# Two-layer conditioned transformer block with attention, gated experts and an MLP

A Trainium2 kernel in raw Bass, and a series of changes to it. Each change is traced through the code, then its result is given.

Every engine walks the same Python list `SCHED`, unrolled at build time, and emits its own part of each stage. The tensor engine fills PSUM banks in two rings of three: score, projection and second-MLP products go to `S_BANKS`, which the vector engine reads and releases through `s_free`, while the `turn` and row-maximum transposes, qkv, first-MLP and exponent inputs go to `T_BANKS`, which the scalar engine reads and releases through `t_free`. `S_AT` and `T_AT` give the running bank count before each stage, so a wait on `s_full`, `t_full`, `s_free` or `t_free` names a position in the schedule. Queries and keys are split into bfloat16 parts, stored to `qk_dram` by the sync queue and loaded back into `Qs` and `Ks`. The negated row maxima travel through `mpart` and `mT` into two extra rows of `Qs`, and slower vector work is queued as generators in `beside`, stepped by `advance()` and drained by `finish()`.

## The inputs

The reference program's inputs, by name, type and shape:

~~~text
x: float32 [2, 512, 144]
cond_1152: float32 [2, 144]
L0_cond_w_adaln: float32 [144, 864]
L0_cond_b_adaln: float32 [864]
L0_cond_w_qkv: float32 [144, 432]
L0_cond_b_qkv: float32 [432]
L0_cond_w_proj: float32 [144, 144]
L0_cond_b_proj: float32 [144]
L0_cond_w_gate: float32 [144, 4]
L0_cond_w1: float32 [4, 144, 576]
L0_cond_b1: float32 [4, 576]
L0_cond_w2: float32 [4, 576, 144]
L0_cond_b2: float32 [4, 144]
L1_cond_w_qkv: float32 [144, 432]
L1_cond_b_qkv: float32 [432]
L1_cond_w_proj: float32 [144, 144]
L1_cond_b_proj: float32 [144]
L1_cond_w_fc1: float32 [144, 576]
L1_cond_b_fc1: float32 [576]
L1_cond_w_fc2: float32 [576, 144]
L1_cond_b_fc2: float32 [144]
L1_cond_w_ada: float32 [144, 864]
L1_cond_b_ada: float32 [864]
~~~

## The kernel

This version passes the check below. Parts that the changes do not touch are left out, as marked.

~~~python
from contextlib import ExitStack
import concourse.bass as bass
from concourse import mybir
F32 = mybir.dt.float32
BF16 = mybir.dt.bfloat16
I32 = mybir.dt.int32
ALU = mybir.AluOpType
ACT = mybir.ActivationFunctionType
AX = mybir.AxisListType
P = 128
B, N, C = 2, 512, 144
NT = N // P
NH, HD = 16, 9
CR = C - P
E, HID = 4, 4 * C
CH = E * HID // P
E2 = E // 2
CHH = CH // 2
CH1 = -(-HID // P)
QKV = 3 + NT // 2
L = 2
EPS = 1e-6
SCALE = HD ** -0.5
PARTS = 3
PAIRS = PARTS * PARTS * HD
MROW = PAIRS
MPARTS = 2
SROWS = MROW + MPARTS
G = 4
HG = NH // G
UNIT_LEAD = 6
OW = 32
STACK = {0: ((0, 2), (16, 1), (32, 0)), 1: ((49, 1), (65, 0)), 2: ((82, 0),)}
BIAS_ROWS = (48, 81, 98)
ROWS = 99
MASK1, MASK2 = 49, 82
WCOLS = {}
_at = 0
for _name, _n in (("qkv0", 3 * C), ("proj0", C), ("gate", E), ("w1", E * HID),
                  ("qkv1", 3 * C), ("proj1", C), ("fc1", HID)):
    WCOLS[_name] = (_at, _n)
    _at += _n
WN = _at
def schedule():
    s = [("ada", 0, 0), ("ln", 0, 0), ("ada", 0, 1), ("ada", 0, 2), ("turn", 0, 0, "a"), ("ada", 1, 0),
         ("ln", 0, 1), ("qkv", 0, 0, 0, 3), ("early", 0), ("qkv", 0, 0, 3, QKV), ("emax", 0, 0), ("early", 1),
         ("emax", 0, 1), ("turn", 0, 1, "a"), ("emax", 0, 2), ("ada", 1, 1), ("emax", 0, 3), ("mturn", 0), ("mturn", 1)]
    s += [("emax", 1, 0), ("ada", 1, 2)] + [("emax", 1, k) for k in range(1, NT)]
    for l in range(L):
        n0 = B * l
        after = {(4, 3): [("osplit", l, 0)], (5, 0): [("turn", l, 0, "a")], (5, 2): [("proj", l, 0), ("ln", l, 2)],
                 (7, 0): [("turn", l, 0, "b")]}
        if l == 0:
            after[7, 1] = [("gate", 0)]
            after[0, 0] = [("qkv", l, 1, 0, 1)]
            after[0, 1] = [("qkv", l, 1, 1, 2)]
            after[0, 2] = [("qkv", l, 1, 2, 3)]
            after[0, 3] = [("qkv", l, 1, 3, QKV)]
        else:
            after[0, 2] = [("turn", l, 1, "a")]
            after[0, 3] = [("qkv", l, 1, 0, 1)]
            after[1, 0] = [("qkv", l, 1, 1, 2)]
            after[1, 1] = [("qkv", l, 1, 2, 3)]
            after[1, 2] = [("qkv", l, 1, 3, QKV)]
        for g in range(B * HG):
            for k in range(NT):
                s += [("slot", n0, g, k)] + after.get((g, k), [])
        s += [("tail", n0, 0), ("tail", n0, 1), ("tail", n0, 2), ("osplit", l, 1)]
        if l == 0:
            s += [("fc1", 0, 0, 0, CHH), ("turn", 0, 1, "a"), ("ybias", 0), ("fc2", 0, 0, 0, 2), ("proj", 0, 1), ("ln", 0, 3),
                  ("fc2", 0, 0, 2, NT), ("fc1", 0, 1, 0, CHH), ("turn", 0, 1, "b"), ("fc2", 0, 1, 0, 2),
                  ("gate", 1), ("fc2", 0, 1, 2, NT)]
            s += [("ln", 1, 0), ("fc1", 1, 0, 0, CHH - 1), ("turn", 1, 0, "a"), ("ybias", 1), ("fc1", 1, 0, CHH - 1, CHH),
                  ("qkv", 1, 0, 0, QKV), ("fc2", 1, 0, 0, NT), ("fc1", 1, 1, 0, 5), ("max", B, 0),
                  ("fc1", 1, 1, 5, 7), ("max", B, 1), ("fc1", 1, 1, 7, CHH)]
            for j in range(NT):
                s += [("max", B, 2 + j), ("fc2", 1, 1, j, j + 1)]
            s += [("ln", 1, 1)]
        else:
            s += [("mlp1", 0, 0, 0, 1), ("turn", 1, 1, "a"), ("proj", 1, 1), ("ln", 1, 3), ("mlp1", 0, 0, 1, CH1),
                  ("mlp2", 0), ("turn", 1, 1, "b"), ("mlp1", 1, 0, 0, CH1), ("mlp2", 1)]
    return s
SCHED = schedule()
LATE0, LATE1 = 10, 6
PIECES = (((0, G), (G, 2 * G), (2 * G, NH)), tuple((h, h + G) for h in range(0, NH, G)))
PIECES_AT = (((1, 1), (1, 3), (2, 1), (2, 3)), ((1, 3), (2, 0), (2, 2), (3, 0)))
EARLY = 6
LATE_FROM = 7
def pieces_after(stage):
    if stage[0] == "qkv" and stage[2] == 0 and stage[3] == 0:
        return [(B * stage[1], piece) for piece in range(len(PIECES[0]))]
    if stage[0] == "slot" and stage[2:] in PIECES_AT[stage[1] // B]:
        return [(stage[1] + 1, PIECES_AT[stage[1] // B].index(stage[2:]))]
    return []
def unit_of(stage):
    u = stage[2] if stage[0] == "max" else NT * stage[2] + stage[3] + UNIT_LEAD if stage[0] == "slot" else None
    return u if u is not None and u < B * NH else None
def tiles_of(stage):
    return stage[3:5] if stage[0] == "max" and len(stage) > 3 else (0, NT)
def turns_pair(stage):
    if stage[0] == "mturn":
        return stage[1]
    if stage[0] not in ("max", "slot") or tiles_of(stage)[1] < NT:
        return None
    u = stage[2] if stage[0] == "max" else NT * stage[2] + stage[3] + UNIT_LEAD
    return (NH * stage[1] + u) // 2 - 1 if u % 2 == 0 and 2 <= u <= B * NH else None
M_ACT = 12
def m_landed(pair):
    return pair % 4, 16 * ((pair if pair < M_ACT else pair - M_ACT) // 4 + 1)
def finishes(stage):
    if stage[0] == "slot" and stage[2]:
        return stage[2] - 1, stage[3]
    if stage[0] == "tail":
        return B * HG - 1, stage[2]
    return None, None
def early_heads(group):
    return range(G * group, min(G * (group + 1), EARLY))
def banks_used(stage):
# ... lines 119 to 149 left out
S_AT, T_AT = [0], [0]
# ... lines 151 to 154 left out
WHERE = {}
for _i, _stage in enumerate(SCHED):
    WHERE[_stage] = _i
PAIR_STAGE = [i for i, stage in enumerate(SCHED) if turns_pair(stage) is not None]
def pair_turned(pair):
    return T_AT[PAIR_STAGE[pair] + 1]
def tile_used(i):
    _, l, b, buf = SCHED[i]
    if buf == "b":
        return max(j for j, s in enumerate(SCHED)
                   if j > i and (s[:2] == ("fc1" if l == 0 else "mlp1", b)))
    first = min(j for j, s in enumerate(SCHED) if j > i and s[0] in ("qkv", "proj"))
    return max(j for j, s in enumerate(SCHED) if s[:3] == SCHED[first][:3])
BACK_STAGE = [i for i, stage in enumerate(SCHED) if finishes(stage)[1] == 2]
def turned_back(gn):
    return S_AT[BACK_STAGE[gn] + 1]
def scores_ended(n):
    n0, b = n - n % B, n % B
    return T_AT[WHERE[("slot", n0, HG * (b + 1) - 1, NT - 1)]] + G
def hidden_parts(e):
    lo, parts = (e % E2) * HID, []
    while lo < (e % E2 + 1) * HID:
        hi = min((lo // P + 1) * P, (e % E2 + 1) * HID)
        parts.append((lo // P, lo % P, lo % P + hi - lo))
        lo = hi
    return parts
def added_before(i):
    same = [j for j in range(i) if SCHED[j][0] == "fc2" and SCHED[j][1] == SCHED[i][1] and
            SCHED[j][3] < SCHED[i][4] and SCHED[i][3] < SCHED[j][4]]
    return same[-1] + 1 if same else i
def turned_at(i):
    kind, b = SCHED[i][0], SCHED[i][2 if SCHED[i][0] in ("qkv", "proj") else 1]
    buf = "a" if kind in ("qkv", "proj") else "b"
    return T_AT[max(j for j in range(i) if SCHED[j][0] == "turn" and SCHED[j][2:] == (b, buf)) + 1]
def hidden_made(i, c):
    for j in range(i - 1, -1, -1):
        if SCHED[j][0] in ("fc1", "mlp1") and SCHED[j][3] <= c < SCHED[j][4]:
            return T_AT[j] + c - SCHED[j][3] + 1
def build(nc, t, out):
    ctx = ExitStack()
    with ctx:
        def sb(name, shape, dt=F32):
            return ctx.enter_context(nc.sbuf_tensor(name, shape, dt))
        def sem(name):
            return ctx.enter_context(nc.semaphore(name))
        banks = [ctx.enter_context(nc.psum_tensor(f"bank{i}", [P, 512], F32)) for i in range(8)]
        S_BANKS, T_BANKS, O_BANKS = banks[0:3], banks[3:6], banks[6:8]
        NS, NTB = len(S_BANKS), len(T_BANKS)
        qk_dram = nc.dram_tensor("qk_parts", (B * L, 2, PARTS, HD * NH, N), BF16, kind="Internal").ap()
        mod_dram = nc.dram_tensor("modulation", (L, 3, B, 2, C), F32, kind="Internal").ap()
# ... lines 205 to 318 left out
        def _(sp):
            def row(v):
                return v.rearrange("(a n) -> a n", a=1)
# ... lines 322 to 350 left out
            for i, stage in enumerate(SCHED):
                if stage[0] == "qkv":
# ... lines 353 to 356 left out
                    for c, w, r, rows, lo in ((0, 0, 0, main, 0), (1, 1, 0, main, 0),
                                              (2, 0, 0, NH, main), (2, 1, NH, NH, main)):
                        if not first <= c < last:
                            continue
                        sp.wait_ge(qk_split, 3 * n + c + 1)
                        sp.dma_start(parts[w, :, lo:lo + rows, :].rearrange("i r n -> r i n"),
                                     qkp[n][r:r + rows, c, :, :]).then_inc(qk_out[n], 16)
                for n, piece in pieces_after(stage):
                    b, parts = n % B, qk_dram[n]
                    sp.wait_ge(qk_out[n], 4 * 16)
                    if n >= B:
                        sp.wait_ge(t_full, scores_ended(n - B))
                    lo, hi = PIECES[b][piece]
                    cols, done = slice(lo * N, hi * N), qk_in[n][piece]
                    src = parts[1].rearrange("j (d h) n -> d j (h n)", h=NH)[:, :, cols]
                    for i_ in range(PARTS):
                        r = HD * PARTS * i_
                        sp.dma_start(Ks[b][r:r + HD * PARTS, lo:hi, :], src).then_inc(done, 16)
                    src = parts[0].rearrange("i (d h) n -> (i d) (h n)", h=NH)[:, cols]
                    for j in range(PARTS):
                        sp.dma_start(Qs[b][j:PAIRS:PARTS, lo:hi, :], src).then_inc(done, 16)
                if stage[0] == "ada" and stage[1:] != (0, 0):
                    _, l, part = stage
                    sp.wait_ge(t_free, T_AT[i + 1])
                    sp.dma_start(mod_dram[l, part], mod_row[l, part]).then_inc(mod_out, 16)
                if stage == ("emax", 1, NT - 1):
                    sp.wait_ge(mod_out, 16 * (3 * L - 1))
                if stage[0] == "slot" and NT * stage[2] + stage[3] >= LATE_FROM and late:
                    done, place, source = late.pop(0)
                    sp.dma_start(place, source).then_inc(done, 16)
        @block.gpsimd
        def _(pool):
            G_ = nc.gpsimd
            sources = {"qkv0": ("L0_cond_w_qkv", "L0_cond_b_qkv"), "proj0": ("L0_cond_w_proj", "L0_cond_b_proj"),
                       "gate": ("L0_cond_w_gate", None), "w1": ("L0_cond_w1", "L0_cond_b1"),
                       "qkv1": ("L1_cond_w_qkv", "L1_cond_b_qkv"), "proj1": ("L1_cond_w_proj", "L1_cond_b_proj"),
                       "fc1": ("L1_cond_w_fc1", "L1_cond_b_fc1")}
            def load_raw(name):
                done = ld_raw[name != "qkv0"]
                w, bias = sources[name]
# ... lines 397 to 410 left out
            step = [0]
            def link(ins):
                step[0] += 1
                ins.then_inc(pool_step, 1)
                pool.wait_ge(pool_step, step[0])
            def split_weights(a, n):
                raw, stk = wraw[:, a:a + n], wstk[:, a:a + n]
                link(G_.tensor_copy(stk, raw))
                link(G_.tensor_scalar(stk, stk, mask1[0:ROWS, 0:1], 0.0, ALU.mult, ALU.add))
                link(G_.tensor_tensor(raw, raw, stk, ALU.add))
                link(G_.tensor_copy(stk, raw))
                link(G_.tensor_scalar(stk, stk, mask2[0:ROWS, 0:1], 0.0, ALU.mult, ALU.add))
                return G_.tensor_tensor(stk, raw, stk, ALU.add)
# ... lines 424 to 446 left out
                    load_raw(name)
            pool.wait_ge(ld_raw[1], 16 * (5 * 3 + 3 * E + 5 * 3))
            for name, last in (("proj0", "gate"), ("w1", "w1"), ("qkv1", "fc1")):
                a, end = WCOLS[name][0], sum(WCOLS[last])
                for at in range(a, end, HID):
                    done = split_weights(at, min(HID, end - at))
                done.then_inc(w_split, 1)
            for i, stage in enumerate(SCHED):
                pair = turns_pair(stage)
                if pair is not None and pair >= M_ACT:
                    n, h = 2 * pair // NH, 2 * pair % NH
                    pool.wait_ge(t_free, T_AT[i + 1])
                    if n >= B:
                        pool.wait_ge(t_full, scores_ended(n - B))
                    pool.dma_start(Qs[n % B][MROW:SROWS, h:h + 2, :], mT[:, pair % 2, :]).then_inc(m_pool[pair % 4], 16)
        @block.vector
        def _(dve):
            V = nc.vector
            step = [0]
            def signal(ins):
                step[0] += 1
                ins.then_inc(dve_step, 1)
                return step[0]
            def link(ins):
                dve.wait_ge(dve_step, signal(ins))
            def take(at):
                dve.wait_ge(s_full, at + 1)
                return S_BANKS[at % NS]
            turn_stages = [i for i, stage in enumerate(SCHED) if stage[0] == "turn"]
            prepared = [0]
            def natural_free():
                if prepared[0]:
                    dve.wait_ge(t_full, T_AT[turn_stages[prepared[0] - 1] + 1])
                prepared[0] += 1
            def split_stack(src):
# ... lines 482 to 498 left out
            def heads_innermost(l):
                a = WCOLS[f"qkv{l}"][0]
                for src, dst in ((wqkv[l][:, :], wqk[l][:, :]), (wstk[:, a:a + 3 * C], wqk_stk[l][:, :])):
                    for w in range(2):
                        ins = V.tensor_copy(dst[:, w * P:(w + 1) * P].rearrange("p (d h) -> p d h", h=NH),
                                      src[:, w * C:(w + 1) * C].rearrange("p (h d) -> p d h", d=HD)[:, 0:HD - 1, :])
                    ins = V.tensor_copy(dst[:, 2 * P:2 * C], src[:, HD - 1:2 * C:HD])
                ins.then_inc(w_ready, 1)
            def heads_early():
                a = WCOLS["qkv0"][0]
                for src, dst in ((wqkv[0][:, :], wearly), (wstk[:, a:a + 3 * C], wearly_stk)):
                    for w in range(2):
                        ins = V.tensor_copy(dst[:, :, w, :].rearrange("p s (j r) -> p s j r", j=G)[:, :, :, 0:HD],
                                            src[:, w * C:w * C + 2 * G * HD]
                                            .rearrange("p (s j d) -> p s j d", j=G, d=HD))
                ins.then_inc(early_ready, 1)
# ... lines 515 to 528 left out
                def centre(tiles):
                    for k in tiles:
                        ins = V.scalar_tensor_tensor(hN[:, k, :], x[:, b, k, :], mv[:, b, k, 0:1],
                                                     mod[l][:, b, scale, :], ALU.subtract, ALU.mult)
                    return ins
# ... lines 534 to 564 left out
            def norm_end(l, b, shift):
                for k in range(NT):
                    ins = V.scalar_tensor_tensor(hN[:, k, :], hN[:, k, :], rs[:, b, k:k + 1], mod[l][:, b, shift, :],
                                                 ALU.mult, ALU.add)
                done = signal(ins)
                yield
                dve.wait_ge(dve_step, done)
                yield from split_stack(hN[:, :, P:C])
            def norm_again(l, b, shift, scale):
                natural_free()
                for k in range(NT):
                    ins = V.scalar_tensor_tensor(hN[:, k, :], x[:, b, k, :], mv[:, b, k, 0:1], mod[l][:, b, scale, :],
                                                 ALU.subtract, ALU.mult)
                done = signal(ins)
                yield
                dve.wait_ge(dve_step, done)
                yield from norm_end(l, b, shift)
            beside = []
            def advance():
                while beside:
                    if next(beside[0], "ended") != "ended":
                        return
                    beside.pop(0)
            def finish():
                while beside:
                    advance()
            def split_max_first(pair, s_at):
                if pair >= 2:
                    dve.wait_ge(t_full, pair_turned(pair - 2))
                dve.wait_ge(s_free, s_at)
                V.tensor_copy(mpart[:, pair % 2, 0, :], nmax[:, pair % 2, :]).then_inc(m_first, 1)
            def split_max_second(pair):
                dve.wait_ge(m_first, pair + 1)
                V.tensor_tensor(mpart[:, pair % 2, 1, :], nmax[:, pair % 2, :], mpart[:, pair % 2, 0, :],
                                ALU.subtract).then_inc(m_split, 1)
            def gate_rows(l, b, gate, tiles):
                return mod[l][:, b, gate, :].unsqueeze(1).to_broadcast([P, tiles, C])
            def split_chunk(n, c, copied):
                rows = (P, P, 2 * NH)[c]
                f, q = qkf[n][0:rows, c, :], qkp[n]
                dve.wait_ge(t_free, copied)
                done = signal(V.tensor_tensor(f, f, q[0:rows, c, 0, :], ALU.subtract))
                yield
                dve.wait_ge(dve_step, done)
                done = signal(V.tensor_copy(q[0:rows, c, 1, :], f))
                yield
                dve.wait_ge(dve_step, done)
                V.tensor_tensor(q[0:rows, c, 2, :], f, q[0:rows, c, 1, :], ALU.subtract).then_inc(qk_split, 1)
            def add_experts(b):
                done = signal(V.tensor_tensor(y[:, :, :], y[:, :, :], gate_rows(0, b, 5, NT), ALU.mult))
                yield
                dve.wait_ge(dve_step, done)
                done = signal(V.tensor_tensor(x[:, b], x[:, b], y[:, :, :], ALU.add))
                yield
                dve.wait_ge(dve_step, done)
            def add_mlp(b, read):
                dve.wait_ge(s_free, read)
                done = signal(V.tensor_tensor(y[:, :, :], y[:, :, :], gate_rows(1, b, 5, NT), ALU.mult))
                yield
                dve.wait_ge(dve_step, done)
                V.tensor_tensor(x[:, b], x[:, b], y[:, :, :], ALU.add).then_inc(x_ready, 1)
# ... lines 626 to 634 left out
            for i, stage in enumerate(SCHED):
# ... lines 636 to 671 left out
                elif kind == "emax":
                    _, group, k = stage
                    for h in early_heads(group):
                        bank = take(s_at + h - G * group)
                        V.tensor_reduce(nmax[:, h // 2 % 2, h % 2 * NT + k:h % 2 * NT + k + 1], bank[:, :], AX.X,
                                        ALU.max, negate=True).then_inc(s_free, 1)
                elif kind == "qkv":
                    _, l, b, first, last = stage
                    n = B * l + b
                    chunks = [c for c in range(3) if first <= c < last]
                    if b:
                        for c in chunks:
                            beside.append(split_chunk(n, c, T_AT[i] + c - first + 1))
                        continue
                    finish()
                    chunks = [split_chunk(n, c, T_AT[i] + c + 1) for c in chunks]
                    for part in range(PARTS):
                        for chunk in chunks:
                            next(chunk, None)
                elif kind == "osplit":
# ... lines 692 to 696 left out
                elif kind == "proj":
                    _, l, b = stage
                    dve.wait_ge(mod_in[l][1], 16)
                    for k in range(NT // 2):
                        bank = take(s_at + k)
                        V.tensor_tensor(attn[:, 2 * k:2 * k + 2, :],
                                        bank[:, 0:2 * C].rearrange("p (t c) -> p t c", t=2),
                                        gate_rows(l, b, 2, 2), ALU.mult).then_inc(s_free, 1)
                    dve.wait_ge(s_free, s_at + NT // 2)
                    link(V.tensor_tensor(x[:, b], x[:, b], attn[:, :, :], ALU.add))
                elif kind == "gate":
# ... lines 708 to 725 left out
                    link(V.reciprocal(gsum[:, :], gsum[:, :]))
                    V.tensor_tensor(cw[b][:, :, :], gex[:, :, :], gsum[:, :].unsqueeze(2).to_broadcast([P, NT, E]),
                                    ALU.mult).then_inc(cw_ready, 1)
                elif kind in ("fc1", "mlp1"):
                    finish()
                    if stage == ("fc1", 0, 1, 0, CHH):
                        dve.wait_ge(ld_w[1], 16 * LATE1)
                        dve.wait_ge(w_split, 4)
                        heads_innermost(1)
                elif kind == "ybias":
                    b = stage[1]
                    finish()
                    dve.wait_ge(cw_ready, b + 1)
                    dve.wait_ge(ld_w[0], 16 * LATE0)
                    for e in range(E):
                        for k in range(NT):
                            if e == 0:
                                ins = V.tensor_scalar(y[:, k, :], b2bc[:, 0, :], cw[b][:, k, 0:1], None, ALU.mult)
                            else:
                                ins = V.scalar_tensor_tensor(y[:, k, :], b2bc[:, e, :], cw[b][:, k, e:e + 1],
                                                             y[:, k, :], ALU.mult, ALU.add)
                        link(ins)
                elif kind == "fc2":
                    _, b, half, lo, hi = stage
                    dve.wait_ge(s_free, S_AT[added_before(i)])
                    for k in range(lo, hi):
                        for e2 in range(E2):
                            e, at = E2 * half + e2, s_at + E2 * (k - lo) + e2
                            bank = take(at)
                            if e2:
                                dve.wait_ge(s_free, at)
                            V.scalar_tensor_tensor(y[:, k, :], bank[:, 0:C], cw[b][:, k, e:e + 1], y[:, k, :],
                                                   ALU.mult, ALU.add).then_inc(s_free, 1)
                            for _ in range(3):
                                advance()
# ... lines 761 to 763 left out
                elif kind == "mlp2":
# ... lines 765 to 768 left out
                    for k in range(NT):
                        bank = take(s_at + k)
                        V.tensor_tensor(y[:, k, :], bank[:, 0:C], bfc2[:, :], ALU.add).then_inc(s_free, 1)
                        if b < B - 1:
                            for _ in range(4):
# ... lines 774 to 783 left out
                if u is not None:
                    pair, odd = (NH * stage[1] + u) // 2, u % 2
                    half = pair % 2
                    for k in range(*tiles_of(stage)):
                        bank = take(s_at + k - tiles_of(stage)[0])
                        V.tensor_reduce(nmax[:, half, odd * NT + k:odd * NT + k + 1], bank[:, :], AX.X, ALU.max,
                                        negate=True).then_inc(s_free, 1)
                        if k == 0 and not odd and u:
                            split_max_first(pair - 1, s_at)
                        elif k == 1 and not odd and u:
                            split_max_second(pair - 1)
                        else:
                            advance()
                            if u < B * NH // 2:
                                advance()
                                advance()
                if turns_pair(stage) is not None and u is None:
                    split_max_first(turns_pair(stage), s_at)
                    split_max_second(turns_pair(stage))
                g, k = finishes(stage)
                if k == 1 and kind == "tail":
                    gn = HG * stage[1] + g
                    dve.wait_ge(p_used, NT * (gn + 1))
                    dve.wait_ge(s_full, turned_back(gn - 2))
                    V.tensor_copy(oT[:, gn % 2, :], O_BANKS[gn % 2][:, :]).then_inc(o_copied, 1)
                if k == 2:
# ... lines 810 to 814 left out
                    V.tensor_tensor(dst, o[:, :, :, 0:HD], rec[:, :, :].unsqueeze(3).to_broadcast([P, NT, G, HD]),
                                    ALU.mult).then_inc(s_free, 1)
                    dve.wait_ge(s_free, at + 1)
        @block.scalar
        def _(act):
            A = nc.scalar
            last_use = {}
            def take(at):
                act.wait_ge(t_full, at + 1)
                return T_BANKS[at % NTB]
            act.dma_start(cT[:, :], t["cond_1152"][:, 0:P].rearrange("b c -> c b"),
                          allow_slow_non_contiguous=True).then_inc(ld_c, 16)
            act.dma_start(cTr[:, :], t["cond_1152"][:, P:C].rearrange("b c -> c b"),
                          allow_slow_non_contiguous=True).then_inc(ld_c, 16)
            act.wait_ge(ones_ready, 1)
            for b in range(B):
                act.dma_start(Ks[b][MROW:SROWS, :, :],
                              onesb.unsqueeze(1).to_broadcast([MPARTS, NH, N])).then_inc(ones_in, 16)
            for i, stage in enumerate(SCHED):
                kind, t_at = stage[0], T_AT[i]
                if kind == "ada":
                    _, l, part = stage
                    if stage[1:] == (0, 0):
                        act.wait_ge(ld_c, 32)
                        A.activation(ex[:, :], cT[:, :], ACT.Exp, scale=-1.0).then_inc(silu_exp, 1)
                        A.activation(exr[:, :], cTr[:, :], ACT.Exp, scale=-1.0).then_inc(silu_exp, 1)
# ... lines 841 to 864 left out
                elif kind == "qkv":
# ... lines 866 to 875 left out
                    for c in range(first, last):
# ... lines 877 to 884 left out
                        elif c == 3:
                            act.wait_ge(p_used, NT * HG * (n - 1))
                        k = c - 3
                        A.activation(Va[b][:, 2 * k:2 * k + 2, :, 0:HD],
                                     bank[:, 0:2 * C].rearrange("p (t h d) -> p t h d", t=2, d=HD),
                                     ACT.Copy).then_inc(t_free, 1)
                elif kind == "early":
                    for w in range(2):
                        bank = take(t_at + w)
                        A.activation(qk_early[stage[1]][:, w, :], bank[:, :], ACT.Copy).then_inc(t_free, 1)
                elif kind == "gate":
                    b = stage[1]
                    act.wait_ge(logit_ready, b + 1)
                    if b:
                        act.wait_ge(cw_ready, b)
                    A.activation(gex[:, :, :], lg[:, :, :], ACT.Exp).then_inc(gate_exp, 1)
                elif kind in ("fc1", "mlp1"):
                    lo, hi = stage[3:5]
                    prev = [j for j in range(i) if SCHED[j][0] in ("fc2", "mlp2")]
                    if prev and lo == 0:
                        act.wait_ge(s_full, S_AT[prev[-1] + 1])
                    if stage[:2] == ("mlp1", 0) and lo == 0:
                        act.wait_ge(qk_out[B * L - 1], 4 * 16)
                    if kind == "fc1" and stage[1:] == (0, 0, 0, CHH):
                        act.wait_ge(w_split, 4)
                    for c in range(lo, hi):
                        rows = P if kind == "fc1" else min(P, HID - c * P)
                        bank = take(t_at + c - lo)
                        A.activation(hmid[0:rows, c, :], bank[0:rows, :], ACT.Gelu_apprx_tanh).then_inc(t_free, 1)
                if kind == "slot":
                    _, n0, g, k = stage
                    done = NT * (HG * n0 + g) + k
                    if g == 0 and k == 0:
                        act.wait_ge(qk_out[n0], 4 * 16)
                    for j in range(G):
                        bank = take(t_at + j)
                        if done >= 2 and j == 0:
                            act.wait_ge(p_used, done - 1)
                        A.activation(probs[:, k % 2, j, :], bank[:, :], ACT.Exp, scale=SCALE).then_inc(t_free, 1)
                pair = turns_pair(stage)
                if pair is not None:
                    if pair >= 2:
                        at, count = m_landed(pair - 2)
                        act.wait_ge((m_in if pair - 2 < M_ACT else m_pool)[at], count)
                    bank = take(T_AT[i + 1] - 1)
                    A.activation(mT[:, pair % 2, :], bank[0:MPARTS * 2 * NT, 0:P // 2].bitcast(BF16), ACT.Copy)\
                        .then_inc(t_free, 1)
                    if pair < M_ACT:
                        n, h = 2 * pair // NH, 2 * pair % NH
                        act.wait_ge(t_free, T_AT[i + 1])
                        act.dma_start(Qs[n][MROW:SROWS, h:h + 2, :], mT[:, pair % 2, :]).then_inc(m_in[pair % 4], 16)
                g, k = finishes(stage)
                if k == 1 and kind == "slot":
                    gn = HG * stage[1] + g
                    act.wait_ge(p_used, NT * (gn + 1))
                    if gn >= 2:
                        act.wait_ge(s_full, turned_back(gn - 2))
                    A.activation(oT[:, gn % 2, :], O_BANKS[gn % 2][:, :], ACT.Copy).then_inc(o_copied, 1)
            for n, (b, tiles) in enumerate(((0, slice(0, NT)), (1, slice(0, NT // 2)), (1, slice(NT // 2, NT)))):
                act.wait_ge(x_ready, n + 1)
                act.dma_start(out[b].rearrange("(t p) c -> p t c", p=P)[:, tiles, :],
                              x[:, b, tiles, :]).then_inc(stored, 16)
            act.wait_ge(stored, 16 * 3)
        @block.tensor
        def _(pe):
            M = nc.tensor
            turns = [0]
            from_attention = set()
            def fill_s(at):
                if at >= NS:
                    pe.wait_ge(s_free, at - NS + 1)
                return S_BANKS[at % NS]
            def fill_t(at):
                if at >= NTB:
                    pe.wait_ge(t_free, at - NTB + 1)
                return T_BANKS[at % NTB]
            def stacked(name, lo, hi):
                a, _ = WCOLS[name]
                return wstk[:, a + lo:a + hi]
            def second(n0, g, k):
                gn = HG * n0 + g
                b, h0 = g // HG, G * (g % HG)
                if k == 0 and gn >= 2:
                    pe.wait_ge(o_copied, gn - 1)
                pe.wait_ge(t_free, T_AT[WHERE[("slot", n0, g, k)]] + G)
                for j in range(G):
                    ins = M.matmul(O_BANKS[gn % 2][OW * j:OW * (j + 1), :], Va[b][:, k, h0 + j, :],
                                   probs[:, k % 2, j, :], start=(k == 0), stop=(k == NT - 1), skip_group_check=True)
                ins.then_inc(p_used, 1)
            for i, stage in enumerate(SCHED):
# ... lines 975 to 1005 left out
                elif kind == "qkv":
                    _, l, b, first, last = stage
                    h, s = hT["a"][b], hS["a"][b]
                    turned = turned_at(i)
                    pe.wait_ge(t_free, turned - 1)
                    pe.wait_ge(w_ready, 1 + l)
                    pe.wait_ge(*((ld_qkv, 16) if l == 0 else (ld_w[1], 16 * LATE1)))
                    for c, lo, cols in ((0, 0, P), (1, P, P), (2, 2 * P, 2 * NH)):
                        if first <= c < last:
                            bank = fill_t(t_at + c - first)
                            M.matmul(bank[0:cols, :], wqk[l][:, lo:lo + cols], h[:, :], start=True, stop=False)
                            pe.wait_ge(t_free, turned)
                            M.matmul(bank[0:cols, :], wqk_stk[l][:, lo:lo + cols], s[:, :],
                                     start=False, stop=True).then_inc(t_full, 1)
                    for k2 in range(max(first - 3, 0), last - 3):
                        bank = fill_t(t_at + 3 + k2 - first)
                        for k in range(2):
                            at = slice((2 * k2 + k) * P, (2 * k2 + k + 1) * P)
                            M.matmul(bank[:, k * C:(k + 1) * C], h[:, at], wqkv[l][:, 2 * C:3 * C],
                                     start=True, stop=False)
                            ins = M.matmul(bank[:, k * C:(k + 1) * C], s[:, at], stacked(f"qkv{l}", 2 * C, 3 * C),
                                           start=False, stop=True)
                        ins.then_inc(t_full, 1)
                elif kind == "early":
                    pe.wait_ge(early_ready, 1)
                    pe.wait_ge(t_free, turned_at(WHERE[("qkv", 0, 0, 0, 3)]))
                    for w in range(2):
                        bank = fill_t(t_at + w)
                        M.matmul(bank[:, :], wearly[:, stage[1], w, :], hT["a"][0][:, :], start=True, stop=False)
                        M.matmul(bank[:, :], wearly_stk[:, stage[1], w, :], hS["a"][0][:, :], start=False, stop=True)\
                            .then_inc(t_full, 1)
                elif kind == "emax":
                    _, group, k = stage
                    pe.wait_ge(t_free, T_AT[WHERE[("early", group)] + 1])
                    qk = qk_early[group]
                    for h in early_heads(group):
# ... lines 1042 to 1045 left out
                elif kind == "proj":
                    _, l, b = stage
                    h, s = hT["a"][b], hS["a"][b]
                    turned = turned_at(i)
                    pe.wait_ge(t_free, turned - 1)
                    pe.wait_ge(w_split, 2 if l == 0 else 4)
                    pe.wait_ge(ld_w[l], 16 * (LATE1 if l else LATE0))
                    for k2 in range(NT // 2):
                        bank = fill_s(s_at + k2)
                        for k in range(2):
                            at = slice((2 * k2 + k) * P, (2 * k2 + k + 1) * P)
                            M.matmul(bank[:, k * C:(k + 1) * C], h[:, at], wproj[l][:, :], start=True, stop=False)
                            if k2 == 0 and k == 0:
                                pe.wait_ge(t_free, turned)
                            ins = M.matmul(bank[:, k * C:(k + 1) * C], s[:, at], stacked(f"proj{l}", 0, C),
                                           start=False, stop=True)
                        ins.then_inc(s_full, 1)
                elif kind == "gate":
                    b = stage[1]
                    h, s = hT["b"][b], hS["b"][b]
                    pe.wait_ge(t_free, turned_at(i))
                    bank = fill_s(s_at)
                    for k in range(NT):
# ... lines 1069 to 1073 left out
                elif kind in ("fc1", "mlp1"):
# ... lines 1075 to 1079 left out
                    turned = turned_at(i)
                    pe.wait_ge(t_free, turned - 1)
                    for c in range(first, last):
                        rows = P if kind == "fc1" else min(P, HID - c * P)
# ... lines 1084 to 1086 left out
                        if c == first:
                            pe.wait_ge(t_free, turned)
                        M.matmul(bank[0:rows, :], stacked(name, lo, lo + rows), s[:, :], start=False, stop=True)\
                            .then_inc(t_full, 1)
                elif kind == "fc2":
                    _, b, half, lo, hi = stage
                    for k in range(lo, hi):
                        at = slice(k * P, (k + 1) * P)
                        for e2 in range(E2):
                            bank = fill_s(s_at + E2 * (k - lo) + e2)
                            parts = hidden_parts(e2)
                            for c, r0, r1 in parts:
                                if k == lo:
                                    pe.wait_ge(t_free, hidden_made(i, c))
                                chunk = CHH * half + c
                                ins = M.matmul(bank[:, 0:C], hmid[r0:r1, c, at], w2[r0:r1, chunk * C:(chunk + 1) * C],
                                               start=(c == parts[0][0]), stop=(c == parts[-1][0]))
                            ins.then_inc(s_full, 1)
                elif kind == "mlp2":
                    for k in range(NT):
                        bank = fill_s(s_at + k)
                        for c in range(CH1):
                            rows = min(P, HID - c * P)
                            if k == 0:
                                pe.wait_ge(t_free, hidden_made(i, c))
                            ins = M.matmul(bank[:, 0:C], hmid[0:rows, c, k * P:(k + 1) * P], wfc2[0:rows, c, :],
                                           start=(c == 0), stop=(c == CH1 - 1))
                        ins.then_inc(s_full, 1)
                u = unit_of(stage)
                first, last = tiles_of(stage)
                for k4 in range(NT):
                    if u is not None and first <= k4 < last:
                        n, h_ = stage[1] + u // NH, u % NH
                        b = n % B
                        for piece, (lo, _) in enumerate(PIECES[b]):
                            if k4 == 0 and (h_ == lo or n == 0 and h_ == EARLY and lo < EARLY):
                                pe.wait_ge(qk_in[n][piece], 16 * 2 * PARTS)
                        bank = fill_s(s_at + k4 - first)
                        M.matmul(bank[:, :], Qs[b][0:MROW, h_, k4 * P:(k4 + 1) * P], Ks[b][0:MROW, h_, :],
                                 start=True, stop=True).then_inc(s_full, 1)
                    if kind == "slot":
                        _, n0, g, k = stage
                        b, h0 = g // HG, G * (g % HG)
                        if n0 == 0 and g == 0 and k == 0 and k4 == 0:
                            pe.wait_ge(ones_in, 16 * B)
                        if k == 0 and k4 % 2 == 0:
                            pair = (NH * n0 + G * g + k4) // 2
                            at, count = m_landed(pair)
                            pe.wait_ge((m_in if pair < M_ACT else m_pool)[at], count)
                        bank = fill_t(t_at + k4)
                        M.matmul(bank[:, :], Ks[b][0:SROWS, h0 + k4, k * P:(k + 1) * P], Qs[b][0:SROWS, h0 + k4, :],
                                 start=True, stop=True).then_inc(t_full, 1)
                if kind == "slot" and (g or k):
                    second(n0, *((g, k - 1) if k else (g - 1, NT - 1)))
                if kind == "tail" and stage[2] == 0:
                    second(stage[1], B * HG - 1, NT - 1)
                pair = turns_pair(stage)
                if pair is not None:
# ... lines 1145 to 1156 left out
def kernel(**inputs):
# ... lines 1158 to 1163 left out
    for name, value in inputs.items():
        a = _np.ascontiguousarray(value)
        arrays[f"in_{name}_dram"] = a
        args[name] = nc.dram_tensor(f"in_{name}_dram", a.shape, _mybir.dt.from_np(a.dtype),
                                    kind="ExternalInput").ap()
    out = nc.dram_tensor("out_0_dram", (B, N, C), F32, kind="ExternalOutput").ap()
# ... lines 1170 to 1173 left out
~~~

## The check

Each version is built for the chip and then run in the instruction-level simulator with its race detector on. The run must end, and the outputs must be finite and agree with the reference within bounds. A version can fail by a data race (a PSUM bank conflict among them), a semaphore race, a deadlock, NaN or inf, wrong values, a read of memory that it has not written, or a refusal by the build. The simulator fills memory that was never written with NaN and refuses most reads of bytes that still belong to an earlier tile.

## Change 1, to the kernel above

~~~diff
--- before.py
+++ after.py
@@ -43,25 +43,20 @@
 WN = _at
 def schedule():
     s = [("ada", 0, 0), ("ln", 0, 0), ("ada", 0, 1), ("ada", 0, 2), ("turn", 0, 0, "a"), ("ada", 1, 0),
-         ("ln", 0, 1), ("qkv", 0, 0, 0, 3), ("early", 0), ("qkv", 0, 0, 3, QKV), ("emax", 0, 0), ("early", 1),
-         ("emax", 0, 1), ("turn", 0, 1, "a"), ("emax", 0, 2), ("ada", 1, 1), ("emax", 0, 3), ("mturn", 0), ("mturn", 1)]
-    s += [("emax", 1, 0), ("ada", 1, 2)] + [("emax", 1, k) for k in range(1, NT)]
+         ("ln", 0, 1), ("qkv", 0, 0, 0, QKV), ("ada", 1, 1), ("ada", 1, 2), ("turn", 0, 1, "a"), ("qkv", 0, 1, 0, QKV)]
+    s += [("max", 0, u) for u in range(UNIT_LEAD)]
     for l in range(L):
         n0 = B * l
         after = {(4, 3): [("osplit", l, 0)], (5, 0): [("turn", l, 0, "a")], (5, 2): [("proj", l, 0), ("ln", l, 2)],
                  (7, 0): [("turn", l, 0, "b")]}
         if l == 0:
             after[7, 1] = [("gate", 0)]
-            after[0, 0] = [("qkv", l, 1, 0, 1)]
-            after[0, 1] = [("qkv", l, 1, 1, 2)]
-            after[0, 2] = [("qkv", l, 1, 2, 3)]
-            after[0, 3] = [("qkv", l, 1, 3, QKV)]
         else:
-            after[0, 2] = [("turn", l, 1, "a")]
-            after[0, 3] = [("qkv", l, 1, 0, 1)]
-            after[1, 0] = [("qkv", l, 1, 1, 2)]
-            after[1, 1] = [("qkv", l, 1, 2, 3)]
-            after[1, 2] = [("qkv", l, 1, 3, QKV)]
+            after[0, 3] = [("turn", l, 1, "a")]
+            after[1, 0] = [("qkv", l, 1, 0, 1)]
+            after[1, 1] = [("qkv", l, 1, 1, 2)]
+            after[1, 2] = [("qkv", l, 1, 2, 3)]
+            after[1, 3] = [("qkv", l, 1, 3, QKV)]
         for g in range(B * HG):
             for k in range(NT):
                 s += [("slot", n0, g, k)] + after.get((g, k), [])
~~~

The change drops the `early`, `emax` and `mturn` stages from `schedule()`, takes the first six heads' maxima in `max` stages, and moves the second batch's `qkv` stages. Two things are to be checked: whether the `split_chunk` steps finish before anything blocks on `qk_out` or `qk_in`, and whether every read of `mod_dram` still follows a `mod_out` wait covering its stores.

`("qkv", 0, 1, 0, QKV)` has b = 1, so three `split_chunk` generators of three steps enter `beside`. An `advance()` that ends one generator starts the next, so seven calls end all three. The following `("max", 0, 0)` has u = 0, which makes three calls on each of four tiles: twelve. Its score matmuls wait for `qk_in[0][0]`, whose loads sync issues at `("qkv", 0, 0, 0, QKV)`, ahead of its `qk_split` waits for 4, 5 and 6. `qk_out[1]` is first waited for at slot (0, 1, 1). This place holds.

Sync stores `mod_dram[l, part]` at every `ada` stage except (0, 0). That is five stores, which raise `mod_out` to 80, or `16 * (3 * L - 1)`. The wait for 80 stands under `if stage == ("emax", 1, NT - 1):`. The new `schedule()` makes no `emax` stage, so the wait is never emitted.

The Trainium skill's DMA page says that queue position does not order a read after an earlier DMA's write; the completion semaphore does. Any later load of `mod_dram` follows no `mod_out` wait, and the program ends with five `mod_out` increments that no engine has waited for.

Verdict: it fails with a semaphore race.

Result: the version failed with a semaphore race.

~~~text
SemaphoreRace: The program ends on core 0 but no engine of the core is ordered after these semaphore increments. Wait for each on core 0 before the program ends (a plain Pool drain also waits for Pool's own DMAs):
  semaphore $122 mod_out: SP (I-62) (incremented it to 16), SP (I-64) (incremented it to 32), SP (I-66) (incremented it to 48), 1 more, and last SP (I-99) (incremented it to 80)
~~~

## Change 2, to the kernel above

This one passes the check and is taken as given; a later change starts from it.

~~~diff
--- before.py
+++ after.py
@@ -679,7 +679,7 @@
                     _, l, b, first, last = stage
                     n = B * l + b
                     chunks = [c for c in range(3) if first <= c < last]
-                    if b:
+                    if n == B * L - 1:
                         for c in chunks:
                             beside.append(split_chunk(n, c, T_AT[i] + c - first + 1))
                         continue
@@ -732,21 +732,20 @@
                         dve.wait_ge(ld_w[1], 16 * LATE1)
                         dve.wait_ge(w_split, 4)
                         heads_innermost(1)
-                elif kind == "ybias":
-                    b = stage[1]
-                    finish()
-                    dve.wait_ge(cw_ready, b + 1)
-                    dve.wait_ge(ld_w[0], 16 * LATE0)
-                    for e in range(E):
-                        for k in range(NT):
-                            if e == 0:
-                                ins = V.tensor_scalar(y[:, k, :], b2bc[:, 0, :], cw[b][:, k, 0:1], None, ALU.mult)
-                            else:
-                                ins = V.scalar_tensor_tensor(y[:, k, :], b2bc[:, e, :], cw[b][:, k, e:e + 1],
-                                                             y[:, k, :], ALU.mult, ALU.add)
-                        link(ins)
                 elif kind == "fc2":
                     _, b, half, lo, hi = stage
+                    if half == 0 and lo == 0:
+                        dve.wait_ge(cw_ready, b + 1)
+                        dve.wait_ge(ld_w[0], 16 * LATE0)
+                        finish()
+                        for e in range(E):
+                            for k in range(NT):
+                                if e == 0:
+                                    ins = V.tensor_scalar(y[:, k, :], b2bc[:, 0, :], cw[b][:, k, 0:1], None, ALU.mult)
+                                else:
+                                    ins = V.scalar_tensor_tensor(y[:, k, :], b2bc[:, e, :], cw[b][:, k, e:e + 1],
+                                                                 y[:, k, :], ALU.mult, ALU.add)
+                            link(ins)
                     dve.wait_ge(s_free, S_AT[added_before(i)])
                     for k in range(lo, hi):
                         for e2 in range(E2):
@@ -794,8 +793,7 @@
                             split_max_second(pair - 1)
                         else:
                             advance()
-                            if u < B * NH // 2:
-                                advance()
+                            if stage[1] and u < B * NH // 2:
                                 advance()
                 if turns_pair(stage) is not None and u is None:
                     split_max_first(turns_pair(stage), s_at)
~~~

## Change 3, on top of change 2

~~~diff
--- before.py
+++ after.py
@@ -67,10 +67,10 @@
                 s += [("slot", n0, g, k)] + after.get((g, k), [])
         s += [("tail", n0, 0), ("tail", n0, 1), ("tail", n0, 2), ("osplit", l, 1)]
         if l == 0:
-            s += [("fc1", 0, 0, 0, CHH), ("turn", 0, 1, "a"), ("ybias", 0), ("fc2", 0, 0, 0, 2), ("proj", 0, 1), ("ln", 0, 3),
+            s += [("fc1", 0, 0, 0, CHH), ("turn", 0, 1, "a"), ("fc2", 0, 0, 0, 2), ("proj", 0, 1), ("ln", 0, 3),
                   ("fc2", 0, 0, 2, NT), ("fc1", 0, 1, 0, CHH), ("turn", 0, 1, "b"), ("fc2", 0, 1, 0, 2),
                   ("gate", 1), ("fc2", 0, 1, 2, NT)]
-            s += [("ln", 1, 0), ("fc1", 1, 0, 0, CHH - 1), ("turn", 1, 0, "a"), ("ybias", 1), ("fc1", 1, 0, CHH - 1, CHH),
+            s += [("ln", 1, 0), ("fc1", 1, 0, 0, CHH - 1), ("turn", 1, 0, "a"), ("fc1", 1, 0, CHH - 1, CHH),
                   ("qkv", 1, 0, 0, QKV), ("fc2", 1, 0, 0, NT), ("fc1", 1, 1, 0, 5), ("max", B, 0),
                   ("fc1", 1, 1, 5, 7), ("max", B, 1), ("fc1", 1, 1, 7, CHH)]
             for j in range(NT):
@@ -85,7 +85,6 @@
 PIECES = (((0, G), (G, 2 * G), (2 * G, NH)), tuple((h, h + G) for h in range(0, NH, G)))
 PIECES_AT = (((1, 1), (1, 3), (2, 1), (2, 3)), ((1, 3), (2, 0), (2, 2), (3, 0)))
 EARLY = 6
-LATE_FROM = 7
 def pieces_after(stage):
     if stage[0] == "qkv" and stage[2] == 0 and stage[3] == 0:
         return [(B * stage[1], piece) for piece in range(len(PIECES[0]))]
@@ -104,9 +103,8 @@
         return None
     u = stage[2] if stage[0] == "max" else NT * stage[2] + stage[3] + UNIT_LEAD
     return (NH * stage[1] + u) // 2 - 1 if u % 2 == 0 and 2 <= u <= B * NH else None
-M_ACT = 12
 def m_landed(pair):
-    return pair % 4, 16 * ((pair if pair < M_ACT else pair - M_ACT) // 4 + 1)
+    return (pair % 4, 16 * (pair // 4 + 1)) if 2 * pair < NH else (pair % 4, 16 * ((pair - NH // 2) // 4 + 1))
 def finishes(stage):
     if stage[0] == "slot" and stage[2]:
         return stage[2] - 1, stage[3]
@@ -381,9 +379,14 @@
                     sp.dma_start(mod_dram[l, part], mod_row[l, part]).then_inc(mod_out, 16)
                 if stage == ("emax", 1, NT - 1):
                     sp.wait_ge(mod_out, 16 * (3 * L - 1))
-                if stage[0] == "slot" and NT * stage[2] + stage[3] >= LATE_FROM and late:
+                if stage[0] == "slot" and late:
                     done, place, source = late.pop(0)
                     sp.dma_start(place, source).then_inc(done, 16)
+                pair = turns_pair(stage)
+                if pair is not None and 2 * pair < NH and stage[0] != "mturn":
+                    n, h = 2 * pair // NH, 2 * pair % NH
+                    sp.wait_ge(t_free, T_AT[i + 1])
+                    sp.dma_start(Qs[n % B][MROW:SROWS, h:h + 2, :], mT[:, pair % 2, :]).then_inc(m_in[pair % 4], 16)
         @block.gpsimd
         def _(pool):
             G_ = nc.gpsimd
@@ -453,7 +456,7 @@
                 done.then_inc(w_split, 1)
             for i, stage in enumerate(SCHED):
                 pair = turns_pair(stage)
-                if pair is not None and pair >= M_ACT:
+                if pair is not None and 2 * pair >= NH:
                     n, h = 2 * pair // NH, 2 * pair % NH
                     pool.wait_ge(t_free, T_AT[i + 1])
                     if n >= B:
@@ -679,7 +682,7 @@
                     _, l, b, first, last = stage
                     n = B * l + b
                     chunks = [c for c in range(3) if first <= c < last]
-                    if n == B * L - 1:
+                    if b:
                         for c in chunks:
                             beside.append(split_chunk(n, c, T_AT[i] + c - first + 1))
                         continue
@@ -793,7 +796,8 @@
                             split_max_second(pair - 1)
                         else:
                             advance()
-                            if stage[1] and u < B * NH // 2:
+                            if u < B * NH // 2:
+                                advance()
                                 advance()
                 if turns_pair(stage) is not None and u is None:
                     split_max_first(turns_pair(stage), s_at)
@@ -923,14 +927,14 @@
                 if pair is not None:
                     if pair >= 2:
                         at, count = m_landed(pair - 2)
-                        act.wait_ge((m_in if pair - 2 < M_ACT else m_pool)[at], count)
+                        act.wait_ge((m_in if 2 * (pair - 2) < NH else m_pool)[at], count)
                     bank = take(T_AT[i + 1] - 1)
                     A.activation(mT[:, pair % 2, :], bank[0:MPARTS * 2 * NT, 0:P // 2].bitcast(BF16), ACT.Copy)\
                         .then_inc(t_free, 1)
-                    if pair < M_ACT:
-                        n, h = 2 * pair // NH, 2 * pair % NH
+                    if kind == "mturn":
                         act.wait_ge(t_free, T_AT[i + 1])
-                        act.dma_start(Qs[n][MROW:SROWS, h:h + 2, :], mT[:, pair % 2, :]).then_inc(m_in[pair % 4], 16)
+                        act.dma_start(Qs[0][MROW:SROWS, 2 * pair:2 * pair + 2, :], mT[:, pair % 2, :])\
+                            .then_inc(m_in[pair % 4], 16)
                 g, k = finishes(stage)
                 if k == 1 and kind == "slot":
                     gn = HG * stage[1] + g
@@ -1130,7 +1134,7 @@
                         if k == 0 and k4 % 2 == 0:
                             pair = (NH * n0 + G * g + k4) // 2
                             at, count = m_landed(pair)
-                            pe.wait_ge((m_in if pair < M_ACT else m_pool)[at], count)
+                            pe.wait_ge((m_in if 2 * pair < NH else m_pool)[at], count)
                         bank = fill_t(t_at + k4)
                         M.matmul(bank[:, :], Ks[b][0:SROWS, h0 + k4, k * P:(k + 1) * P], Qs[b][0:SROWS, h0 + k4, :],
                                  start=True, stop=True).then_inc(t_full, 1)
~~~

The change removes `ybias`, `LATE_FROM` and `M_ACT`, restores the earlier splitting and `advance()` counts, and divides the `mT` stores among the scalar, sync and Pool queues at pair `NH // 2`. Two things are to be checked: whether `m_landed` matches each pair's `m_in` or `m_pool` increments, and whether sync's `qk_split` and `qk_out` waits never depend on `mT` stores queued behind them.

Pairs 0 and 1 are stored by scalar at `mturn`, and pairs 2 to 7 by sync at slots (0, 0, 0) to (0, 2, 2). Each `m_in` semaphore gets two stores, and `16 * (pair // 4 + 1)` asks for 16, then 32. Pairs 8 to 31 are Pool's, six per `m_pool` semaphore, and `16 * ((pair - NH // 2) // 4 + 1)` runs from 16 to 96. Scalar waits for pair - 2 before copying a pair, so two stores on one semaphore, four pairs apart, are never in flight together. The counts match.

Sync issues pair 2 before its `qk_split` wait for 4. The waits for 4, 5 and 6 are met in slots (0, 0, 1) to (0, 0, 3), where 12, 6 and 12 `advance()` calls serve three steps each. None of these slots has k = 0, so their matmuls wait for no `mT` store; pairs 2 and 3 are first needed at slot (0, 1, 0). Scalar's copy of pair 3 needs pair 1, its own store. The four stores behind `qk_out[1]` are issued before slot (0, 1, 1), so nothing ahead of pairs 5 to 7 needs them. `late` pops wait for nothing.

Verdict: it passes the check.

Result: the version passed the check.

## Change 4, on top of change 3

~~~diff
--- before.py
+++ after.py
@@ -1030,7 +1030,7 @@
                         ins.then_inc(t_full, 1)
                 elif kind == "early":
                     pe.wait_ge(early_ready, 1)
-                    pe.wait_ge(t_free, turned_at(WHERE[("qkv", 0, 0, 0, 3)]))
+                    pe.wait_ge(t_free, T_AT[WHERE[("turn", 0, 0, "a")] + 1])
                     for w in range(2):
                         bank = fill_t(t_at + w)
                         M.matmul(bank[:, :], wearly[:, stage[1], w, :], hT["a"][0][:, :], start=True, stop=False)
@@ -1121,7 +1121,7 @@
                         n, h_ = stage[1] + u // NH, u % NH
                         b = n % B
                         for piece, (lo, _) in enumerate(PIECES[b]):
-                            if k4 == 0 and (h_ == lo or n == 0 and h_ == EARLY and lo < EARLY):
+                            if k4 == 0 and h_ == lo:
                                 pe.wait_ge(qk_in[n][piece], 16 * 2 * PARTS)
                         bank = fill_s(s_at + k4 - first)
                         M.matmul(bank[:, :], Qs[b][0:MROW, h_, k4 * P:(k4 + 1) * P], Ks[b][0:MROW, h_, :],
~~~

The change writes the turn count that `early` waits for directly from `T_AT`, and makes score matmuls wait for `qk_in` only at a piece's first head. Two things are to be checked: whether the new `t_free` count covers the turn that fills `hT` and `hS`, and whether every piece of `Qs[0]` and `Ks[0]` is waited for before its first read.

`WHERE[_stage] = _i` runs over all of `SCHED`, so a repeated stage keeps its last index. `("turn", 0, 0, "a")` stands before `("early", 0)` and, through `(5, 0): [("turn", l, 0, "a")]` with l = 0, again after slot (0, 5, 0). `early` therefore waits for a `t_free` count behind the second turn. The 21 slots from (0, 0, 0) to (0, 5, 0) lie between, and each fills four T banks, so at least 84 of the awaited releases belong to later stages.

The tensor engine parks in `("early", 0)` before that stage's first `fill_t`. Scalar, which makes the releases, parks in `bank = take(t_at + w)` of that stage, because `t_full` needs the matmul behind the parked wait. Vector goes on to `("emax", 0, 0)` and waits for `s_full`, which only the tensor engine raises. The circle is closed.

For n = 0 the first unit is `UNIT_LEAD` = 6, so `h_` never equals 0 or 4, and pieces 0 and 1 of `Qs[0]` and `Ks[0]` are never waited for, though head 6 lies in piece 1. That race sits in slot (0, 0, 0), which the tensor engine never reaches.

Verdict: it deadlocks.

Result: the version deadlocked.

~~~text
DeadlockException: Deadlock detected!
simulate(): machine quiescent with 19 timeline(s) still parked — deadlock:
  core 0 I-2127: parked on SemWait { wait: SyncWait { sync_type: semaphore, id: 118, ant_name: Some("t_full"), wait_mode: sem_ge_imm, wait_value: Some(11), wait_reg: None }, receive_overhead_ns: 8 }
  core 0 I-2129: parked on DeviceAcquire { device: Engine { engine: Activation, component: WAIT_STAGE }, role: OTHER, parts: DeviceParts { mask: 65535, mode: 0 } }
  core 0 I-2132: parked on DeviceAcquire { device: Engine { engine: Activation, component: WAIT_STAGE }, role: OTHER, parts: DeviceParts { mask: 65535, mode: 0 } }
  core 0 I-3122: parked on SemWait { wait: SyncWait { sync_type: semaphore, id: 119, ant_name: Some("t_free"), wait_mode: sem_ge_imm, wait_value: Some(124), wait_reg: None }, receive_overhead_ns: 12 }
[cut]
~~~
